# A change to a kernel

A Trainium2 kernel in Tile. Each change is traced through the code before it is run; then its result is given, and at the end why.

## The inputs

From the reference program:

~~~python
kernel_name = 'mk_adaln_d2_jaxref_r8_5f5e69'
~~~

The reference program's inputs, by name, type and shape:

~~~text
L0_attn_X: float32 [32, 256, 128]
L0_attn_W_q: float32 [128, 128]
L0_attn_W_k: float32 [128, 128]
L0_attn_W_v: float32 [128, 128]
L0_attn_b_q: float32 [128]
L0_attn_b_k: float32 [128]
L0_attn_b_v: float32 [128]
L0_ffn_w_gate: float32 [352, 128]
L0_ffn_w_up: float32 [352, 128]
L0_ffn_w_down: float32 [128, 352]
L0_c: float32 [32, 128]
L0_wmod: float32 [128, 768]
L1_attn_qkv_kernel: float32 [128, 384]
L1_attn_qkv_bias: float32 [1, 384]
L1_ffn_gate_w: float32 [8, 128]
L1_ffn_w1: float32 [8, 128, 704]
L1_ffn_w2: float32 [8, 704, 128]
L1_ffn_w3: float32 [8, 128, 704]
L1_c: float32 [32, 128]
L1_wmod: float32 [128, 768]
~~~

## The kernel

This version passes the check below. Parts that the changes do not touch are left out, as marked.

~~~python
import math
from collections import deque
from contextlib import ExitStack
import concourse.bass as bass
import concourse.tile as tile
from concourse import mybir
from concourse.masks import make_identity
from concourse._compat import with_exitstack
F32 = mybir.dt.float32
BF16 = mybir.dt.bfloat16
I32 = mybir.dt.int32
U32 = mybir.dt.uint32
# ... lines 13 to 15 left out
PSUM = bass.MemoryType.PSUM
P = 128
D = 128
TPG = 4
GT = TPG * P
# ... lines 21 to 27 left out
def adaln_two_layers(ctx: ExitStack, tc: tile.TileContext, ins, out: bass.AP):
    nc = tc.nc
    X = ins["L0_attn_X"].flatten_outer_dims()
    NTOK = X.shape[0]
    NG = NTOK // GT
    NB = ins["L0_c"].shape[0]
# ... lines 34 to 41 left out
    NP = len(PAIRS)
    ST, HALF = 256, 128
# ... lines 44 to 47 left out
    TOKEN, WEIGHT, RES, GATE, ROW = D, D + 1, D + 3, 2 * D + 3, 3 * D + 3
    NONE = 1 << 20
    HEADS, G, C = 16, 16, 8
    HPT = P // HEADS
    NPOS = HEADS * G
    SCALE0 = 1.0 / math.sqrt(D)
    SCALE1 = 1.0 / math.sqrt(2.0 * D)
    const = ctx.enter_context(tc.tile_pool(name="const", bufs=1))
    xpool = ctx.enter_context(tc.tile_pool(name="xres", bufs=1))
    ln = ctx.enter_context(tc.tile_pool(name="ln", bufs=3))
    dram = ctx.enter_context(tc.tile_pool(name="dram", bufs=1, space=bass.MemoryType.DRAM))
# ... lines 59 to 66 left out
    mps = mod_in.enter_context(tc.tile_pool(name="modps", bufs=2, space=PSUM))
# ... lines 68 to 75 left out
    c_sb = [mod_load(f"c{l}", ins[f"L{l}_c"], [NB, D]) for l in range(2)]
    wmod_sb = [mod_load(f"wmod{l}", ins[f"L{l}_wmod"], [D, 6 * D]) for l in range(2)]
    xg = []
    for g in range(NG):
        xg.append(xpool.tile([P, TPG, D], F32, tag=f"x{g}", name=f"x{g}"))
    def load_x(g):
        nc.sync.dma_start(xg[g], X[g * GT : (g + 1) * GT, :].rearrange("(i p) d -> p i d", p=P))
# ... lines 83 to 86 left out
    bq = raw_load("bq", ins["L0_attn_b_q"].unsqueeze(1), [D, 1])
    bk = raw_load("bk", ins["L0_attn_b_k"].unsqueeze(1), [D, 1])
# ... lines 89 to 92 left out
    for which in ("gate", "up"):
# ... lines 94 to 99 left out
    for g in range(3, NG):
# ... lines 101 to 103 left out
    slots = dram.tile([ROWS, ROW], F32, name="slots")
    ident = const.tile([P, P], F32, tag="ident", name="ident")
    make_identity(nc, ident)
# ... lines 107 to 109 left out
    for l in range(2):
        sc = mp.tile([NB, D], F32, tag=f"sc{l}", name=f"sc{l}")
        nc.scalar.activation(sc, c_sb[l], AF.Silu)
        pt = mps.tile([P, 512], F32, tag="mps", name=f"mps_t{l}")
        nc.tensor.transpose(pt[:, :NB], sc, ident[:NB, :NB])
        scT = mp.tile([D, NB], F32, tag=f"scT{l}", name=f"scT{l}")
        nc.vector.tensor_copy(scT, pt[:, :NB])
        pm = mps.tile([P, 512], F32, tag="mps", name=f"mps_m{l}")
        for k in range(6):
            nc.tensor.matmul(
                pm[:, k * NB : (k + 1) * NB],
# ... lines 121 to 125 left out
        m = const.tile([D, 6, NB], F32, tag=f"mod{l}", name=f"mod{l}")
        nc.vector.tensor_copy(m.rearrange("p k b -> p (k b)"), pm[:, : 6 * NB])
        for k in (1, 4):
            nc.vector.tensor_scalar_add(m[:, k, :], m[:, k, :], 1.0)
        for k in (2, 5):
            mag = mp.tile([D, NB], F32, tag=f"mag{l}{k}", name=f"mag{l}{k}")
            nc.scalar.activation(mag, m[:, k, :], AF.Abs)
            nc.vector.tensor_scalar_max(mag, mag, 0.25)
            sgn = mp.tile([D, NB], F32, tag=f"sgn{l}{k}", name=f"sgn{l}{k}")
            nc.vector.tensor_scalar(sgn, m[:, k, :], 0.0, 2.0, ALU.is_ge, ALU.mult)
            nc.vector.scalar_tensor_tensor(m[:, k, :], sgn, -1.0, mag, ALU.add, ALU.mult)
        modT.append(m)
    mod_in.close()
    def moments(g, tag):
        x = xg[g]
        st = ln.tile([P, TPG, 6], F32, tag="st", name=f"st{tag}{g}")
        mv = ln.tile([P, TPG, 2], F32, tag="mv", name=f"mv{tag}{g}")
        for i in range(TPG):
# ... lines 144 to 149 stand in the diff
        nmean = ln.tile([P, TPG], F32, tag=f"nmean{tag}", name=f"nmean{tag}{g}")
        nc.gpsimd.tensor_tensor(nmean, mv[:, :, 0], rstd, ALU.mult)
        nc.gpsimd.tensor_scalar(nmean, nmean, -1.0, None, ALU.mult)
        return nmean, rstd
    def scaled(g, tag, nmean, rstd):
        x = xg[g]
        xn = ln.tile([P, TPG, D], F32, tag="xn", name=f"xn{tag}{g}")
        for i in range(TPG):
            nc.scalar.activation(
                xn[:, i, :], x[:, i, :], AF.Identity, bias=nmean[:, i : i + 1], scale=rstd[:, i : i + 1]
            )
        return xn
    def transposed(ps, src):
        for i in range(TPG):
            nc.tensor.transpose(ps[:, i * P : (i + 1) * P], src(i), ident)
    def modulated(dst, ps, mod, k, g):
        for h in range(2):
            b = 2 * g + h
            nc.scalar.activation(
                dst[:, h * 256 : (h + 1) * 256],
                ps[:, h * 256 : (h + 1) * 256],
                AF.Identity,
                bias=mod[:, k, b : b + 1],
                scale=mod[:, k + 1, b : b + 1],
            )
    def gated(dst, src, mod, k, g):
        for h in range(2):
            b = 2 * g + h
            nc.scalar.activation(
                dst[:, h * 256 : (h + 1) * 256],
                src[:, h * 256 : (h + 1) * 256],
                AF.Copy,
                scale=mod[:, k, b : b + 1],
            )
    def spread(ps, col):
        nc.tensor.transpose(ps, col.to_broadcast([D, P]), ident)
    with ExitStack() as ph:
        wsb = ph.enter_context(tc.tile_pool(name="b_w", bufs=1))
        empty = wsb.tile([P, ROW], F32, tag="empty", name="empty")
        nc.gpsimd.memset(empty, 0.0)
        nc.gpsimd.memset(empty[:, TOKEN : TOKEN + 1].bitcast(I32), NONE)
        for n in range(NP):
            nc.sync.dma_start(
                slots[n * NTOK : n * NTOK + ST, :].rearrange("(p n) c -> p n c", p=P),
                empty.unsqueeze(1).to_broadcast([P, ST // P, ROW]),
            )
        one = ph.enter_context(tc.tile_pool(name="ab_one", bufs=1))
        sb2 = ph.enter_context(tc.tile_pool(name="ab_sb2", bufs=2))
        sb3 = ph.enter_context(tc.tile_pool(name="ab_sb3", bufs=3))
        sb4 = ph.enter_context(tc.tile_pool(name="ab_sb4", bufs=4))
        ps = ph.enter_context(tc.tile_pool(name="ab_ps", bufs=3, space=PSUM))
        ps_s = ph.enter_context(tc.tile_pool(name="a_ps_s", bufs=2, space=PSUM))
        ps_h = ph.enter_context(tc.tile_pool(name="b_ps_h", bufs=1, space=PSUM))
        ps_g = ph.enter_context(tc.tile_pool(name="b_ps_g", bufs=1, space=PSUM))
        ps_u = ph.enter_context(tc.tile_pool(name="b_ps_u", bufs=1, space=PSUM))
# ... lines 205 to 207 left out
        def stats(tag, g):
            kept["stats" + tag, g] = moments(g, tag)
        def norm(tag, g):
            kept["xn" + tag, g] = scaled(g, tag, *kept.pop(("stats" + tag, g)))
        def turn(tag, g, k):
            xn = kept.pop(("xn" + tag, g))
            pt = ps.tile([P, 512], F32, tag="ps", name=f"{tag}_xt{g}")
            transposed(pt, lambda i: xn[:, i, :])
            hT = sb2.tile([D, GT], F32, tag=f"hT{tag}", name=f"{tag}_hT{g}")
            modulated(hT, pt, modT[0], k, g)
            kept["hT" + tag, g] = hT
        def residual(tag, g):
            po = kept.pop(("po" + tag, g))
            xf = xg[g].rearrange("p i d -> p (i d)")
# ... lines 222 to 224 left out
            po = ps.tile([P, 512], F32, tag="ps", name=f"{tag}_po{g}")
            transposed(po, lambda i: oT[:, i * P : (i + 1) * P])
            kept["po" + tag, g] = po
        def a_qk(g):
            hT = kept.pop(("hTa", g))
            pq = ps.tile([P, 512], F32, tag="ps", name=f"a_pq{g}")
# ... lines 231 to 233 left out
            pk = ps.tile([P, 512], F32, tag="ps", name=f"a_pk{g}")
# ... lines 235 to 238 left out
        def a_v(g):
            hT = kept["hTa", g]
            pv = ps.tile([P, TPG, D], F32, tag="ps", name=f"a_pv{g}")
# ... lines 242 to 273 left out
        def a_ratio(g, h):
            p, sm = kept["p", g, h]
            rs = sb4.tile([P, 2], F32, tag="rs", name=f"a_rs{g}_{h}")
            nc.vector.reciprocal(rs, sm)
            kept["p", g, h] = p, rs
        def a_probs(g, h):
            p, rs = kept["p", g, h]
            nc.gpsimd.tensor_tensor(p, p, rs.unsqueeze(2).to_broadcast([P, 2, 256]), ALU.mult)
        def a_turn_probs(g, h):
            p, _ = kept.pop(("p", g, h))
            pt = ps.tile([P, 2, 256], F32, tag="ps", name=f"a_pt{g}_{h}")
# ... lines 285 to 293 left out
            av = ps.tile([P, 512], F32, tag="ps", name=f"a_av{g}")
# ... lines 295 to 308 left out
        def fp4_rounding(pool, src, sc, n, p, tag, name):
            F = FP4_BLOCK
# ... lines 311 to 313 left out
            xn = pool.tile([p, n, F], F32, tag=f"xn{tag}", name=f"qx{name}")
# ... lines 315 to 330 left out
        wT = {which: wsb.tile([D, HID0], F32, tag=f"w{which}T", name=f"w{which}T") for which in ("gate", "up")}
# ... lines 332 to 350 left out
                    pw = ps.tile([P, 512], F32, tag="ps", name=f"b_pwd{ci}")
# ... lines 352 to 354 left out
            pw = ps.tile([P, 512], F32, tag="ps", name=f"b_pw{which}")
# ... lines 356 to 360 left out
        def b_tokens(g):
            hT = kept.pop(("hTb", g))
# ... lines 363 to 375 left out
        def b_turn(g):
            hq = kept.pop(("hq", g))
            pt = ps.tile([P, 512], F32, tag="ps", name=f"b_qt{g}")
            transposed(pt, lambda i: hq[:, i, :])
            hT = sb2.tile([D, GT], F32, tag="hqT", name=f"b_hqT{g}")
# ... lines 381 to 383 left out
        def b_gate(g, i):
            hT = kept["hqT", g]
            pg = ps_g.tile([P, 512], F32, tag="g", name=f"b_pg{g}_{i}")
            nc.tensor.matmul(pg[:, :HID0], lhsT=hT[:, i * P : (i + 1) * P], rhs=wT["gate"], start=True, stop=True)
# ... lines 388 to 390 left out
        def b_up(g, i):
            hT = kept["hqT", g]
            pu = ps_u.tile([P, 512], F32, tag="u", name=f"b_pu{g}_{i}")
            nc.tensor.matmul(pu[:, :HID0], lhsT=hT[:, i * P : (i + 1) * P], rhs=wT["up"], start=True, stop=True)
            kept["pu", g, i] = pu
        def b_product(g, i):
            nc.vector.tensor_tensor(
                kept["hh", g][:, i, :], kept.pop(("sl", g, i)), kept.pop(("pu", g, i))[:, :HID0], ALU.mult
            )
        def b_scale_h(g):
            kept.pop(("hqT", g))
            kept["sch", g] = fp4_scale(sb2, by_block(kept["hh", g]), NH, P, "h", f"h{g}")
        def b_round_h(g, k):
            if k == 0:
                hh, sc = kept.pop(("hh", g)), kept.pop(("sch", g))
                kept["rh", g] = fp4_rounding(one, by_block(hh), sc, NH, P, "h", f"h{g}")
            made = next(kept["rh", g])
            if k == 2:
                kept["rh", g] = made
        def b_restore_h(g):
            hq2 = sb2.tile([P, TPG, HID0], F32, tag="hq2", name=f"b_hq2{g}")
            fp4_restored(by_block(hq2), *kept.pop(("rh", g)), NH, P)
            kept["hq2", g] = hq2
        def b_turn_h(g, ci):
            c0, cn = HCH[ci]
            if ci == 0:
                kept["hq2T", g] = one.tile([P, len(HCH), GT], F32, tag="hq2T", name=f"b_hq2T{g}")
            hq2 = kept["hq2", g]
            pt = ps.tile([P, 512], F32, tag="ps", name=f"b_pt{g}_{ci}")
            transposed(pt[:cn, :], lambda i: hq2[:, i, c0 : c0 + cn])
            nc.scalar.copy(kept["hq2T", g][:cn, ci, :], pt[:cn, :])
        def b_down(g):
            kept.pop(("hq2", g))
            hq2T = kept.pop(("hq2T", g))
            py = ps.tile([P, 512], F32, tag="ps", name=f"b_py{g}")
# ... lines 426 to 430 left out
            oT = one.tile([D, GT], F32, tag="oTb", name=f"b_oT{g}")
            gated(oT, py, modT[0], 5, g)
            kept["oTb", g] = oT
        period = [
            (4, a_scores, 0), (4, a_scores, 1), (4, a_max, 0), (4, a_max, 1), (4, a_exp, 0), (4, a_exp, 1),
            (3, back, "a"), (3, residual, "a"), (3, stats, "b"), (5, a_v), (5, a_v_bias), (5, a_qk), (1, b_turn),
            (4, a_ratio, 0), (4, a_ratio, 1), (4, a_probs, 0), (4, a_probs, 1), (2, b_round_x), (2, b_restore_x),
            (1, b_gate, 0), (1, b_up, 0), (-1, b_turn_h, 0), (-1, b_turn_h, 1), (6, stats, "a"), (3, norm, "b"),
# ... lines 439 to 444 left out
        def take(step, lead, of, *more):
            g = step + lead
            if 0 <= g < NG:
                if of in (stats, norm, turn, residual, back):
                    of(more[0], g, *more[1:])
                else:
                    of(g, *more)
        with tc.manual_schedule(
            engines={mybir.EngineType.PE, mybir.EngineType.DVE, mybir.EngineType.Activation, mybir.EngineType.Pool}
        ):
            for t in range(-6, NG + 1):
                for lead, *piece in period:
                    take(t, lead, *piece)
                for of, ahead in ((turn_weights, 4), (quantise_weights, 5)):
                    if 0 <= t + ahead < 3:
                        of(("gate", "up", "down")[t + ahead])
    raw_in.close()
    dw = ctx.enter_context(tc.tile_pool(name="r_one", bufs=1))
    r_sb2 = ctx.enter_context(tc.tile_pool(name="r_sb2", bufs=2))
    r_rows = ctx.enter_context(tc.tile_pool(name="r_rows", bufs=5))
    r_ps = ctx.enter_context(tc.tile_pool(name="r_ps", bufs=1, space=PSUM))
    with ExitStack() as ph:
# ... lines 467 to 472 stand in the diff
        ps_o = ph.enter_context(tc.tile_pool(name="c_ps_o", bufs=1, space=PSUM))
        wr = dw.tile([NEXP, D], F32, tag="wr", name="wr")
        nc.sync.dma_start(wr, ins["L1_ffn_gate_w"])
        pw = ps.tile([P, 512], F32, tag="ps", name="d_pwr")
        nc.tensor.transpose(pw[:, :NEXP], wr, ident[:NEXP, :NEXP])
        wrT = dw.tile([D, NEXP], F32, tag="wrT", name="wrT")
        nc.vector.tensor_copy(wrT, pw[:, :NEXP])
        E = ACTIVE
        BATCHES = [list(range(b, min(b + 3, NG - 1))) for b in range(0, NG - 1, 3)] + [[NG - 1]]
        EARLY = BATCHES[-3][-1]
        NT = max(map(len, BATCHES)) * TPG
        later = dw.tile([P, NT, E], F32, tag="later", name="later")
        for e in range(E):
            nc.gpsimd.memset(later[:, :, e : e + 1], float(E - 1 - e))
        nxt = dw.tile([P, NP], F32, tag="nxt", name="nxt")
        for n in range(NP):
            nc.gpsimd.memset(nxt[:, n : n + 1], float(n * NTOK))
        before_f = dw.tile([P, P], F32, tag="before_f", name="before_f")
        nc.gpsimd.memset(before_f, 1.0)
        nc.gpsimd.affine_select(
            out=before_f, in_=before_f, compare_op=ALU.is_gt, fill=0.0, base=0,
            pattern=[[1, P]], channel_multiplier=-1,
# ... lines 495 to 499 left out
        gates = {}
        for k in (2, 5):
            gates[k] = dram.tile([NB, D], F32, name=f"gates{k}")
            pw = ps.tile([P, 512], F32, tag="ps", name=f"d_pgate{k}")
            nc.tensor.transpose(pw[:NB, :D], modT[1][:, k, :], ident)
            gateT = dw.tile([NB, D], F32, tag=f"gateT{k}", name=f"gateT{k}")
            nc.vector.tensor_copy(gateT, pw[:NB, :D])
            nc.sync.dma_start(gates[k][:, :], gateT)
        ones_b = dw.tile([P, P], BF16, tag="ones_b", name="ones_b")
        nc.gpsimd.memset(ones_b, 1.0)
        L = 32
        HR = L // 2
        B = 64
        NQ = NPOS // B
        NB2 = TPG // 2
        NU = NB2 * 2 * 2
        NBK = NB2 * 2 * NQ
        SEEN = [[(3, 0, 4 * B), (0, 4 * B, B)], [(2, 0, 3 * B), (1, 3 * B, 2 * B)]]
        SEES = [[(0, B, 4 * B), (3, 0, B)], [(1, 0, 3 * B), (2, 3 * B, 2 * B)]]
        W = 5 * B
        assert L * B == 2 * 2 * 2 * NPOS and P == 2 * B == 4 * L
        identb = one.tile([P, P], BF16, tag="identb", name="identb")
        nc.vector.tensor_copy(identb, ident)
        def column(name, pattern):
            row = one.tile([P, P], F32, tag="row", name=f"row_{name}")
            dims = {f"d{n}": k for n, (_, k) in enumerate(pattern)}
            nc.gpsimd.iota(
                row.rearrange("p (" + " ".join(dims) + ") -> p " + " ".join(dims), **dims), pattern=pattern, base=0,
                channel_multiplier=0, allow_small_or_imprecise_dtypes=True,
            )
            pw = ps.tile([P, 512], F32, tag="ps", name=f"c_col_{name}")
            nc.tensor.transpose(pw[:, :P], row, ident)
            col = one.tile([P, 1], F32, tag=f"col_{name}", name=f"col_{name}")
            nc.vector.tensor_copy(col, pw[:, 0:1])
            return col
        posq = column("pos", [[0, 2], [1, B]])
        which_h = column("h", [[0, 4], [1, 2], [0, HR]])
        half = one.tile([P, 2], F32, tag="half", name="half")
        nc.vector.tensor_copy(half[:, 1:2], which_h)
        nc.vector.tensor_scalar(half[:, 0:1], which_h, -1.0, 1.0, ALU.mult, ALU.add)
        posk = one.tile([P, B], F32, tag="posk", name="posk")
        nc.gpsimd.iota(posk, pattern=[[1, B]], base=0, channel_multiplier=0, allow_small_or_imprecise_dtypes=True)
        mask_q = one.tile([P, 2, B], BF16, tag="mask_q", name="mask_q")
        for j in range(2):
            nc.vector.tensor_scalar(mask_q[:, j, :], posk, posq, MASKED, ALU.is_gt, ALU.mult)
        toks = []
        for i in range(2):
            t = one.tile([P, 3, G, L], F32, tag=f"tok{i}", name=f"tok{i}")
            nc.gpsimd.memset(t, 0.0)
            for col in (C, HR + C):
                nc.gpsimd.memset(t[:, 1:3, :, col : col + 1], 1.0)
# ... lines 551 to 566 stand in the diff
            j, h = divmod(i, 2)
            pq = ps.tile([P, 512], F32, tag="ps", name=f"c_pq{g}_{i}")
            nc.tensor.matmul(
                pq[:, : 3 * D], lhsT=m["hT"][:, i * P : (i + 1) * P], rhs=wqkv, start=True, stop=True
            )
            nc.vector.tensor_tensor(
                toks[j].rearrange("p t g c -> p g t c")[:, :, :, h * HR : h * HR + C], split(pq[:, : 3 * D]), split(bqkv), ALU.add
            )
        def c_rows(g, j, t):
            m = made[g]
            if t == 0:
                if j == 0:
                    m["q"] = sb3.tile([P, NB2, 2 * NPOS], F32, tag="q", name=f"c_q{g}")
# ... lines 580 to 587 stand in the diff
            for h in range(2):
                nc.scalar.activation(
                    qx[:, :, h, :], m["q"][:, j, :].rearrange("p (b n) -> p b n", n=B), AF.Copy, scale=half[:, h : h + 1]
                )
        def c_apart_k(g, j):
            m = made[g]
            kx = m["kx", j] = sb5.tile([P, 2 * NPOS, 2], F32, tag="kx", name=f"c_kx{g}_{j}")
            for h in range(2):
# ... lines 596 to 611 stand in the diff
                nc.tensor.transpose(pt[:, b, :], vx[:, at : at + P], ident)
            nc.scalar.copy(m["vT", j][:, NQ * e : NQ * (e + 1), :, :].rearrange("p j l c -> p j (l c)"), pt)
        def maxima(u):
            g, n = u
            j, e, sub = n // 4, n // 2 % 2, n % 2
            qx, k = made[g]["qx", j], made[g]["k", j]
            if n == 0:
                outs["mx", g] = sb2.tile([P, NU, 4, 5], F32, tag="mx", name=f"c_mx{g}")
            mx = outs["mx", g]
            s = [ps_s.tile([P, 2, 512], F32, tag="s", name=f"c_s{g}_{n}_{x}") for x in range(2)]
            for x, (b, at, w) in enumerate(SEEN[sub]):
                for lane in range(4):
                    rows = slice(lane * L, (lane + 1) * L)
                    nc.tensor.matmul(
                        s[lane // 2][:, lane % 2, at : at + w],
                        lhsT=qx[rows, NQ * e + b, :, :].rearrange("p h n -> p (h n)"),
                        rhs=k[rows, e * NPOS : e * NPOS + w], start=(x == 0), stop=False,
                    )
            for lane in range(4):
                to = s[lane // 2][:, lane % 2, 0:W].rearrange("p (b n) -> p b n", n=B)
                nc.tensor.matmul(
                    to[:, 3:5, :] if sub == 0 else to[:, 2:5:2, :], lhsT=identb, rhs=mask_q, start=False, stop=True,
                )
            for x in range(2):
                nc.vector.tensor_reduce(
                    mx[:, n, 2 * x : 2 * x + 2, :],
                    s[x][:, :, 0:W].rearrange("p l (b n) -> p l b n", n=B),
                    AX.X, ALU.max, negate=True,
                )
        def gather_maxima(g):
            mx = outs.pop(("mx", g)).rearrange("p (u s) l b -> p s u l b", s=2)
            m = sb2.tile([P, 4, NU // 2, NQ], F32, tag="m", name=f"c_m{g}")
            to = lambda b: m.rearrange("p l u b -> p b u l")[:, b, :, :]
            nc.vector.tensor_reduce(to(3), mx[:, 0, :, :, 0:4], AX.X, ALU.min)
            nc.vector.tensor_copy(to(0), mx[:, 0, :, :, 4])
            nc.vector.tensor_reduce(to(2), mx[:, 1, :, :, 0:3], AX.X, ALU.min)
            nc.vector.tensor_tensor(to(1), mx[:, 1, :, :, 3], mx[:, 1, :, :, 4], ALU.min)
# ... lines 649 to 657 stand in the diff
                for h in range(2):
                    row = lane * L + h * HR + C
                    nc.sync.dma_start(
                        q[row : row + 1, :, :], mT[lane * NBK : (lane + 1) * NBK, h * B : (h + 1) * B]
                    )
        def probs(u):
            g, n = u
            j, e, sub = n // 4, n // 2 % 2, n % 2
            q, kx = made[g]["q"][:, j, :], made[g]["kx", j].rearrange("p n h -> p (n h)")
            s = [ps_s.tile([P, 2, 512], F32, tag="s", name=f"c_t{g}_{n}_{x}") for x in range(2)]
            for x, (b, at, w) in enumerate(SEES[sub]):
                for lane in range(4):
                    rows = slice(lane * L, (lane + 1) * L)
                    nc.tensor.matmul(
                        s[lane // 2][:, lane % 2, at : at + w],
                        lhsT=kx[rows, (NQ * e + b) * P : (NQ * e + b + 1) * P],
                        rhs=q[rows, (e + 1) * NPOS - w : (e + 1) * NPOS], start=(x == 0), stop=(x == 1),
                    )
            p = []
            for x in range(2):
                t = sb5.tile([P, 2, 6 * B], F32, tag="p", name=f"c_p{g}_{n}_{x}")
                nc.scalar.activation(t[:, :, 0:W], s[x][:, :, 0:W], AF.Exp, scale=SCALE1)
                diagonal = t.rearrange("p l (b n) -> p (l b) n", n=B)[:, 0::3, :] if sub else t[:, :, 0 : 2 * B]
                nc.gpsimd.affine_select(
                    out=diagonal, in_=diagonal, compare_op=ALU.is_ge, fill=0.0, base=1,
                    pattern=[[0, 4], [2, B]] if sub else [[0, 2], [0, 2], [2, B]], channel_multiplier=-1,
# ... lines 684 to 686 left out
        def values(u, p):
            g, n = u
            j, e, sub = n // 4, n // 2 % 2, n % 2
            v = made[g]["vT", j]
            if n % 4 == 0:
                outs["po"] = ps_o.tile([P, 512], F32, tag="po", name=f"c_po{g}_{j}")
            po = outs["po"]
            for x, (b, at, w) in enumerate(SEES[sub]):
                for lane in range(4):
                    rows = slice(lane * L, (lane + 1) * L)
                    nc.tensor.matmul(
                        po[rows, (e + 1) * NPOS - w : (e + 1) * NPOS], lhsT=v[:, NQ * e + b, lane, :],
                        rhs=p[lane // 2][:, lane % 2, at : at + w], start=(sub == 0 and x == 0), stop=(sub == 1 and x == 1),
                    )
            if n % 4 == 3:
                if j == 0:
                    outs["o", g] = r_sb2.tile([P, NB2, G, L], F32, tag="o", name=f"c_o{g}")
                nc.vector.transpose(outs["o", g][:, j, :, :], po.rearrange("p (r g) -> p g r", g=G))
        def c_ratio(g):
            made.pop(g)
            o = outs.pop(("o", g)).rearrange("p j g (h c) -> p j g h c", h=2)
            rs = r_sb2.tile([P, NB2, G, 2], F32, tag="rs", name=f"c_rs{g}")
            nc.vector.reciprocal(
# ... lines 710 to 726 stand in the diff
            )
        def c_add(g):
            nc.gpsimd.tensor_tensor(xg[g], xg[g], outs.pop(("a", g))[0], ALU.add)
        toward, batch_of = {}, {}
# ... lines 731 to 751 stand in the diff
            transposed(pt, lambda i: m["xn"][:, i, :])
            m["hT"] = dw.tile([D, GT], F32, tag="hT", name=f"d_hT{g}")
            modulated(m["hT"], pt, modT[1], 3, g)
        def d_logits(g):
            m = toward[g]
            n = batch_of[g].index(g)
            if n == 0:
                outs["lg"] = r_sb2.tile([P, NT, E], F32, tag="lg", name=f"d_lg{g}")
            pl = r_ps.tile([P, TPG, E], F32, tag="ps", name=f"d_pl{g}")
            for i in range(TPG):
                nc.tensor.matmul(
                    pl[:, i, :], lhsT=m["hT"][:, i * P : (i + 1) * P], rhs=wrT[:, :E], start=True, stop=True
                )
            m["lg"] = outs["lg"]
            nc.scalar.copy(outs["lg"][:, n * TPG : (n + 1) * TPG, :], pl)
        def d_back(g):
            m = toward[g]
            pt = r_ps.tile([P, TPG, D], F32, tag="ps", name=f"d_ht{g}")
            for i in range(TPG):
                nc.tensor.transpose(pt[:, i, :], m["hT"][:, i * P : (i + 1) * P], ident)
            nc.scalar.copy(m["rows"][:, :, 0:D], pt)
# ... lines 773 to 775 left out
        def d_probs(g):
            m = toward[g]
            nt = len(batch_of[g]) * TPG
            m["per"] = per = lambda a: a.to_broadcast([P, nt, E])
# ... lines 780 to 785 left out
        def d_rank(g):
            m = toward[g]
# ... lines 788 to 790 left out
            nc.vector.tensor_tensor(pr, pr, m["per"](z), ALU.mult)
# ... lines 792 to 798 left out
        def d_choose(g):
            m = toward[g]
            sel, cw, tot = small(g, "sel", E), small(g, "cw", E), small(g, "tot", 1)
            nc.vector.tensor_scalar(sel, m["rank"], 1.5, None, ALU.is_lt)
            nc.vector.tensor_tensor(cw, sel, m["pr"], ALU.mult)
            nc.vector.tensor_reduce(tot, cw, AX.X, ALU.add)
            nc.vector.reciprocal(tot, tot)
            nc.vector.tensor_tensor(cw, cw, m["per"](tot), ALU.mult)
            m["sel"], m["cw"] = sel, cw
        def d_pair(g):
            m = toward[g]
# ... lines 810 to 812 left out
            for e in range(E - 1):
                k = E - 1 - e
                to = slice(n, n + k)
                first = lambda a: a[:, :, e : e + 1].to_broadcast([P, nt, k])
                nc.vector.tensor_tensor(pair[:, :, to], sel[:, :, e + 1 :], first(sel), ALU.mult)
                nc.vector.tensor_tensor(wa[:, :, to], pair[:, :, to], first(cw), ALU.mult)
                nc.vector.tensor_tensor(wb[:, :, to], pair[:, :, to], cw[:, :, e + 1 :], ALU.mult)
# ... lines 820 to 823 left out
        def d_count(g):
# ... lines 825 to 833 left out
            pn = r_ps.tile([P, NT + 1, NP], F32, tag="ps", name=f"d_pn{g}")
# ... lines 835 to 843 left out
            at = m["at"] = r_sb2.tile([P, NT + 1, NP], F32, tag="at", name=f"d_at{g}")
# ... lines 845 to 848 left out
        def d_place(g):
# ... lines 850 to 859 left out
        def d_scatter(g, k):
# ... lines 861 to 863 left out
            else:
                n, i = divmod(k, TPG)
                put = nc.gpsimd.indirect_dma_start(
# ... lines 867 to 882 left out
        def row_const(name, shape, values):
            t = consts[name] = dw.tile(shape, F32, tag=f"t_{name}", name=f"t_{name}")
            flat = t.rearrange("o a b -> o (a b)")
            for n, x in enumerate(values):
# ... lines 887 to 890 left out
        NMOST = max(n for n, _ in KINDS)
        number = dw.tile([1, NMOST], F32, tag="t_number", name="t_number")
        nc.gpsimd.iota(
            number, pattern=[[1, NMOST]], base=0, channel_multiplier=0, allow_small_or_imprecise_dtypes=True
# ... lines 895 to 901 left out
        def tables(kind):
            nt, width = KINDS[kind]
            t = lambda n, shape, ty=F32: (one if kind else dw).tile([1] + shape, ty, tag=f"t_{n}{kind}", name=f"t_{n}{kind}")
            full, whole = t("full", [NP]), t("whole", [NP], I32)
            nc.vector.scalar_tensor_tensor(
                full, nxt[0:1, :], float(width - 1) if kind == 2 else 0.0, region, ALU.add, ALU.subtract
            )
            nc.vector.tensor_copy(whole, full)
            nc.vector.tensor_scalar(whole, whole, width.bit_length() - 1, None, ALU.arith_shift_right)
            nc.vector.tensor_copy(full, whole)
            if kind > 0:
                nc.vector.scalar_tensor_tensor(full, done, float(-(ST // width)), full, ALU.mult, ALU.add)
            tri, begin = t("tri", [NP, NP]), t("begin", [NP])
            nc.vector.tensor_tensor(tri, earlier, full.unsqueeze(1).to_broadcast([1, NP, NP]), ALU.mult)
            nc.vector.tensor_reduce(begin, tri, AX.X, ALU.add)
            off, last = t("off", [NP]), t("last", [NP])
            nc.vector.scalar_tensor_tensor(off, begin, float(-width), region, ALU.mult, ALU.add)
            if kind > 0:
                nc.vector.scalar_tensor_tensor(off, done, float(ST), off, ALU.mult, ALU.add)
            nc.vector.scalar_tensor_tensor(last, nxt[0:1, :], float(-width), region, ALU.add, ALU.max)
            nc.vector.tensor_tensor(coef[:, 0, :], off[:, 1:], off[:, : NP - 1], ALU.subtract)
            nc.vector.tensor_tensor(coef[:, 3, :], last[:, 1:], last[:, : NP - 1], ALU.subtract)
            past, part, to = t("past", [nt, NP - 1]), t("part", [nt, 4, NP - 1]), t("to", [nt, 4])
            nc.vector.tensor_tensor(
                past, number[:, :nt].unsqueeze(2).to_broadcast([1, nt, NP - 1]),
                begin[:, 1:].unsqueeze(1).to_broadcast([1, nt, NP - 1]), ALU.is_ge,
            )
            nc.vector.tensor_tensor(
                part, past.unsqueeze(2).to_broadcast([1, nt, 4, NP - 1]),
                coef.unsqueeze(1).to_broadcast([1, nt, 4, NP - 1]), ALU.mult,
            )
            nc.vector.tensor_reduce(to, part, AX.X, ALU.add)
            nc.vector.tensor_scalar(to[:, :, 0], to[:, :, 0], off[:, 0:1], None, ALU.add)
            nc.vector.scalar_tensor_tensor(to[:, :, 0], number[:, :nt], float(width), to[:, :, 0], ALU.mult, ALU.add)
            nc.vector.tensor_scalar(to[:, :, 3], to[:, :, 3], last[:, 0:1], None, ALU.add)
            nc.vector.tensor_tensor(to[:, :, 0], to[:, :, 0], to[:, :, 3], ALU.min)
            nc.vector.tensor_scalar(to[:, :, 2], to[:, :, 2], 1.0, None, ALU.add)
            told[kind] = t("told", [nt, 4], I32)
            nc.vector.tensor_copy(told[kind], to)
            if kind < 2:
                more = t("more", [NP])
                nc.vector.tensor_scalar(more, begin, -1.0, float(nt), ALU.mult, ALU.add)
                nc.vector.tensor_scalar(more, more, 0.0, None, ALU.max)
                nc.vector.tensor_tensor(more, more, full, ALU.min)
                nc.vector.tensor_tensor(done, done, more, ALU.add)
        LAG = NU + 2
        BEHIND = 2
# ... lines 949 to 986 stand in the diff
                if 0 <= g < NG:
                    piece(g, *more)
        with tc.manual_schedule(
            engines={mybir.EngineType.PE, mybir.EngineType.DVE, mybir.EngineType.Activation, mybir.EngineType.Pool}
        ):
            for n in range(-2 * NU, 0):
                pieces(n, 0)
                pieces(n, 1)
            units = [(g, n) for g in range(NG) for n in range(NU)]
            ready = deque()
# ... lines 997 to 1010 stand in the diff
            for n in range(len(units) + LAG + BEHIND, (NG + 5) * NU + 4):
                for k in range(2):
                    for lead, piece, more in beside[n % NU][k]:
                        g = n // NU + lead
                        if 0 <= g < NG and piece(g, *more) is not False:
                            yield
    with ExitStack() as ph:
        one = ph.enter_context(tc.tile_pool(name="d_one", bufs=1))
        sb2 = ph.enter_context(tc.tile_pool(name="d_sb2", bufs=2))
        sb3 = ph.enter_context(tc.tile_pool(name="d_sb3", bufs=3))
        sb4 = ph.enter_context(tc.tile_pool(name="d_sb4", bufs=4))
        ps = ph.enter_context(tc.tile_pool(name="d_ps", bufs=1, space=PSUM))
        ps_g = ph.enter_context(tc.tile_pool(name="d_ps_g", bufs=2, space=PSUM))
        ps_u = ph.enter_context(tc.tile_pool(name="d_ps_u", bufs=2, space=PSUM))
        ps_y = ph.enter_context(tc.tile_pool(name="d_ps_y", bufs=1, space=PSUM))
        parts = []
        for c in range(NCH):
# ... lines 1028 to 1036 left out
        never = "made on the chip from counts of tokens, within these bounds for any counts"
# ... lines 1038 to 1046 left out
        def load(n):
            st = width(n)
            r = value(n, 0, ROWS - st)
            sl = sb4.tile([P, ST // P, ROW], F32, tag="slot", name=f"d_slot{n}")[:, : st // P, :]
            get = nc.sync.dma_start(sl, slots[bass.ds(r, st), :].rearrange("(b p) c -> p b c", p=P))
            if n < FIRST:
                tc.add_manual_dep(
                    get.ins, outs["last early"].ins.name,
                    mybir.DependencyInfo(mybir.DependencyClass.Sync, mybir.DependencyReason.DATA),
                    reason="rows of the early groups",
# ... lines 1057 to 1081 left out
        def turn(n):
            sl, st = loaded[n][0], width(n)
            pt = ps.tile([P, ST], F32, tag="ps", name=f"d_st{n}")[:, :st]
            for b in range(st // P):
                nc.tensor.transpose(pt[:, b * P : (b + 1) * P], sl[:, b, 0:D], ident)
            hT = sb2.tile([D, ST], F32, tag="sT", name=f"d_sT{n}")[:, :st]
            nc.vector.tensor_copy(hT, pt)
            turned[n] = hT
        def tile_of(n):
            sl, wg, wu, wd = loaded.pop(n)
            hT = turned.pop(n)
            st = width(n)
# ... lines 1094 to 1178 left out
~~~

## The check

Each version is built for the chip and then run in the instruction-level simulator with its race detector on. The run must end, and the outputs must be finite and agree with the reference within bounds. A version can fail by a data race, a semaphore race, a deadlock, NaN or inf, wrong values, a read of memory that it has not written, or a refusal by the build. The simulator fills memory that was never written with NaN and refuses most reads of bytes that still belong to an earlier tile. Tile gives a tile its slot at its first write; tiles of one tag take their slots in the order in which the code first writes them, while other ready work may be reordered; a deadlock over slots is found when the kernel is built.

## Change 1, to the kernel above

~~~diff
--- before.py
+++ after.py
@@ -144,6 +144,8 @@
             nc.vector.bn_stats(st[:, i, :], x[:, i, :])
         for i in range(TPG):
             nc.vector.bn_aggr(mv[:, i, :], st[:, i, :])
+        return scales(mv, g, tag)
+    def scales(mv, g, tag):
         rstd = ln.tile([P, TPG], F32, tag=f"rstd{tag}", name=f"rstd{tag}{g}")
         nc.gpsimd.tensor_scalar(rstd, mv[:, :, 1], LN_EPS, None, ALU.add)
         nc.gpsimd.tensor_tensor(rstd, rstd, mhalf, ALU.pow)
@@ -467,6 +469,7 @@
         one = ph.enter_context(tc.tile_pool(name="c_one", bufs=1))
         sb2 = ph.enter_context(tc.tile_pool(name="c_sb2", bufs=2))
         sb3 = ph.enter_context(tc.tile_pool(name="c_sb3", bufs=3))
+        sb4 = ph.enter_context(tc.tile_pool(name="c_sb4", bufs=4))
         sb5 = ph.enter_context(tc.tile_pool(name="c_sb5", bufs=5))
         ps = r_ps
         ps_s = ph.enter_context(tc.tile_pool(name="c_ps_s", bufs=3, space=PSUM))
@@ -551,16 +554,34 @@
             toks.append(t)
         made, outs = {}, {}
         split = lambda a: a.rearrange("p (g t c) -> p g t c", g=G, t=3)
-        def c_start(g):
-            made[g] = {"stats": moments(g, "c")}
-        def c_norm(g):
-            m = made[g]
-            m["xn"] = scaled(g, "c", *m["stats"])
+        def moments_half(m, g, tag, h):
+            x = xg[g]
+            if h == 0:
+                m["mv"] = ln.tile([P, TPG, 2], F32, tag=f"mv{tag}", name=f"mv{tag}{g}")
+            st = ln.tile([P, 2, 6], F32, tag=f"st{tag}", name=f"st{tag}{g}_{h}")
+            for i in range(2):
+                nc.vector.bn_stats(st[:, i, :], x[:, 2 * h + i, :])
+            for i in range(2):
+                nc.vector.bn_aggr(m["mv"][:, 2 * h + i, :], st[:, i, :])
+            if h == 1:
+                m["stats"] = scales(m.pop("mv"), g, tag)
+        def scaled_half(m, g, tag, h):
+            nmean, rstd = m["stats"]
+            if h == 0:
+                m["xn"] = ln.tile([P, TPG, D], F32, tag="xn", name=f"xn{tag}{g}")
+            for i in range(2 * h, 2 * h + 2):
+                nc.scalar.activation(
+                    m["xn"][:, i, :], xg[g][:, i, :], AF.Identity, bias=nmean[:, i : i + 1], scale=rstd[:, i : i + 1]
+                )
+        def c_start(g, h):
+            moments_half(made.setdefault(g, {}), g, "c", h)
+        def c_norm(g, h):
+            scaled_half(made[g], g, "c", h)
         def c_turn(g):
             m = made[g]
             pt = ps.tile([P, 512], F32, tag="ps", name=f"c_xt{g}")
             transposed(pt, lambda i: m["xn"][:, i, :])
-            m["hT"] = one.tile([D, GT], F32, tag="hT", name=f"c_hT{g}")
+            m["hT"] = sb2.tile([D, GT], F32, tag="hT", name=f"c_hT{g}")
             modulated(m["hT"], pt, modT[1], 0, g)
         def c_qkv(g, i):
             m = made[g]
@@ -580,8 +601,7 @@
                 to = m["q"][:, j, :]
             else:
                 to = m["kv"[t - 1], j] = sb2.tile([P, 2 * NPOS], F32, tag="kv"[t - 1], name=f"c_{'kv'[t - 1]}{g}_{j}")
-            to = to.rearrange("p (g r) -> p g r", g=G) if t == 2 else to.rearrange("p (r g) -> p g r", g=G)
-            nc.vector.transpose(to, toks[j][:, t, :, :])
+            nc.vector.transpose(to.rearrange("p (r g) -> p g r", g=G), toks[j][:, t, :, :])
         def c_apart_q(g, j):
             m = made[g]
             qx = m["qx", j] = sb2.tile([P, 2 * NQ, 2, B], F32, tag="qx", name=f"c_qx{g}_{j}")
@@ -596,16 +616,14 @@
                 nc.gpsimd.tensor_scalar(kx[:, :, h], m["k", j], half[:, h : h + 1], None, ALU.mult)
         def c_apart_v(g, j):
             m = made[g]
-            vx = m["vx", j] = sb2.tile([P, 2 * HR, G, 2], F32, tag="vx", name=f"c_vx{g}_{j}")
+            vx = m["vx", j] = sb2.tile([P, 2 * NPOS, 2], F32, tag="vx", name=f"c_vx{g}_{j}")
             for h in range(2):
-                nc.scalar.activation(
-                    vx[:, :, :, h], m["v", j].rearrange("p (g r) -> p r g", g=G), AF.Copy, scale=half[:, h : h + 1]
-                )
+                nc.scalar.activation(vx[:, :, h], m["v", j], AF.Copy, scale=half[:, h : h + 1])
         def c_v(g, j, e):
             m = made[g]
             if e == 0:
-                m["vT", j] = sb5.tile([P, 2 * NQ, 4, L], F32, tag="vT", name=f"c_vT{g}_{j}")
-            vx = m["vx", j].rearrange("p r g h -> p (r g h)")
+                m["vT", j] = sb4.tile([P, 2 * NQ, 4, L], F32, tag="vT", name=f"c_vT{g}_{j}")
+            vx = m["vx", j].rearrange("p n h -> p (n h)")
             pt = ps.tile([P, NQ, P], F32, tag="ps", name=f"c_pv{g}_{j}_{e}")
             for b in range(NQ):
                 at = (NQ * e + b) * P
@@ -649,9 +667,11 @@
             outs["m", g] = m
         def spread_maxima(g):
             m = outs.pop(("m", g))
+            pt = outs["pm", g] = ps.tile([P, 512], F32, tag="ps", name=f"c_pm{g}")
+            nc.tensor.transpose(pt[: 4 * NBK, :P], m.rearrange("p l u b -> p (l u b)"), ident)
+        def place_maxima(g):
+            pt = outs.pop(("pm", g))
             q = made[g]["q"].rearrange("p j (b n) -> p (j b) n", n=B)
-            pt = ps.tile([P, 512], F32, tag="ps", name=f"c_pm{g}")
-            nc.tensor.transpose(pt[: 4 * NBK, :P], m.rearrange("p l u b -> p (l u b)"), ident)
             mT = sb2.tile([4 * NBK, P], F32, tag="mT", name=f"c_mT{g}")
             nc.vector.tensor_copy(mT, pt[: 4 * NBK, :P])
             for lane in range(4):
@@ -710,17 +730,20 @@
                 rs.rearrange("p j g h -> p (j g) h"), o.rearrange("p j g h c -> p (j g) h c")[:, :, :, C]
             )
             a = dw.tile([P, TPG, D], F32, tag="a", name=f"c_a{g}")
-            for h in range(2):
-                nc.vector.tensor_tensor(
-                    a.rearrange("p (j h) (g c) -> p h j g c", h=2, c=C)[:, h, :, :, :], o[:, :, :, h, 0:C],
-                    rs[:, :, :, h : h + 1].to_broadcast([P, NB2, G, C]), ALU.mult,
-                )
             gate = dw.tile([P, 2, D], F32, tag="gate", name=f"c_gate{g}")
             for h in range(2):
                 nc.sync.dma_start(gate[:, h, :], gates[2][2 * g + h : 2 * g + h + 1, :].to_broadcast([P, D]))
-            outs["a", g] = a, gate
+            outs["a", g] = a, gate, o, rs
+            c_share(g, 0)
+        def c_share(g, h):
+            a, _, o, rs = outs["a", g]
+            nc.vector.tensor_tensor(
+                a.rearrange("p (j h) (g c) -> p h j g c", h=2, c=C)[:, h, :, :, :], o[:, :, :, h, 0:C],
+                rs[:, :, :, h : h + 1].to_broadcast([P, NB2, G, C]), ALU.mult,
+            )
         def c_gate(g):
-            a, gate = outs["a", g]
+            c_share(g, 1)
+            a, gate, *_ = outs["a", g]
             per_batch = a.rearrange("p (b i) d -> p b i d", b=2)
             nc.vector.tensor_tensor(
                 per_batch, per_batch, gate.unsqueeze(2).to_broadcast([P, 2, TPG // 2, D]), ALU.mult
@@ -731,21 +754,24 @@
         for groups in BATCHES:
             for g in groups:
                 batch_of[g] = groups
-        def d_start(g):
-            toward[g] = {"stats": moments(g, "d")}
-            rows = toward[g]["rows"] = r_rows.tile([P, TPG, ROW], F32, tag="rows", name=f"d_rows{g}")
-            nc.gpsimd.iota(
-                rows[:, :, TOKEN : TOKEN + 1].bitcast(I32), pattern=[[P, TPG], [0, 1]], base=g * GT,
-                channel_multiplier=1,
-            )
-            nc.gpsimd.tensor_copy(rows[:, :, RES : RES + D], xg[g])
-            for h in range(2):
-                nc.sync.dma_start(
-                    rows[:, 2 * h : 2 * h + 2, GATE : GATE + D],
-                    gates[5][2 * g + h : 2 * g + h + 1, :].unsqueeze(1).to_broadcast([P, 2, D]),
-                )
-        def d_norm(g):
-            toward[g]["xn"] = scaled(g, "d", *toward[g]["stats"])
+        def d_start(g, h):
+            m = toward.setdefault(g, {})
+            moments_half(m, g, "d", h)
+            if h == 0:
+                rows = m["rows"] = r_rows.tile([P, TPG, ROW], F32, tag="rows", name=f"d_rows{g}")
+                nc.gpsimd.iota(
+                    rows[:, :, TOKEN : TOKEN + 1].bitcast(I32), pattern=[[P, TPG], [0, 1]], base=g * GT,
+                    channel_multiplier=1,
+                )
+                for h in range(2):
+                    nc.sync.dma_start(
+                        rows[:, 2 * h : 2 * h + 2, GATE : GATE + D],
+                        gates[5][2 * g + h : 2 * g + h + 1, :].unsqueeze(1).to_broadcast([P, 2, D]),
+                    )
+        def d_keep(g):
+            nc.gpsimd.tensor_copy(toward[g]["rows"][:, :, RES : RES + D], xg[g])
+        def d_norm(g, h):
+            scaled_half(toward[g], g, "d", h)
         def d_turn(g):
             m = toward[g]
             pt = r_ps.tile([P, 512], F32, tag="ps", name=f"d_xt{g}")
@@ -949,38 +975,42 @@
         beside = [[[], []] for _ in range(NU)]
         def put(n, k, lead, piece, *more):
             beside[n][k].append((lead, piece, more))
-        put(0, 0, -1, gather_maxima)
-        put(0, 1, -1, spread_maxima)
-        put(1, 1, 2, c_start)
-        put(3, 1, 2, c_norm)
-        put(1, 0, 1, c_turn)
+        for h in range(2):
+            put(h, 0, 2, c_start, h)
+            put(5 + 2 * h, 1, 2, c_norm, h)
+        put(0, 0, 1, c_turn)
         for i in range(TPG):
-            put((2 + 2 * i) % NU, 0, 1 - (2 + 2 * i) // NU, c_qkv, i)
+            put((2 + 2 * i) % NU, 1, 1 - (2 + 2 * i) // NU, c_qkv, i)
         for j in range(NB2):
             for n, k, piece, more in (
-                (5, 1, c_rows, (0,)), (6, 1, c_rows, (1,)), (6, 1, c_apart_q, ()), (7, 0, c_rows, (2,)),
-                (7, 1, c_apart_k, ()), (7 + j, 1, c_apart_v, ()), (9, 1, c_v, (0,)), (12 - j, 1, c_v, (1,)),
+                (5, 0, c_rows, (0,)), (6, 1, c_apart_q, ()), (7, 0, c_rows, (1,)), (8, 1, c_apart_k, ()),
+                (10, 0, c_rows, (2,)), (12, 1, c_apart_v, ()), (13, 1, c_v, (0,)), (15, 1, c_v, (1,)),
             ):
                 n += 4 * j
                 put(n % NU, k, 1 - n // NU, piece, j, *more)
-        put(3, 1, -2, c_ratio)
-        put(4, 0, -2, c_gate)
-        put(4, 1, -2, c_add)
-        put(6, 1, -2, d_start)
-        put(0, 1, -3, d_norm)
-        put(2, 1, -3, d_turn)
-        put(4, 1, -3, d_logits)
-        put(5, 1, -3, d_back)
+        put(0, 0, -1, gather_maxima)
+        put(1, 0, -1, spread_maxima)
+        put(1, 0, -1, place_maxima)
+        put(4, 0, -2, c_ratio)
+        put(5, 0, -2, c_gate)
+        put(5, 1, -2, c_add)
+        for h in range(2):
+            put(6 + h, 0, -2, d_start, h)
+            put(1 + 2 * h, 1, -3, d_norm, h)
+        put(2, 1, -3, d_keep)
+        put(4, 0, -3, d_turn)
+        put(6, 0, -3, d_logits)
+        put(2, 0, -4, d_back)
         last_of = lambda piece: lambda g, *more: piece(g, *more) if g == batch_of[g][-1] else False
         for n, k, lead, piece in (
-            (4, 1, -3, d_probs), (5, 1, -3, d_rank), (6, 1, -3, d_choose), (7, 1, -3, d_pair),
-            (1, 0, -4, d_count), (2, 1, -4, d_place),
+            (1, 0, -4, d_probs), (2, 0, -4, d_rank), (3, 0, -4, d_choose), (4, 0, -4, d_pair),
+            (5, 0, -4, d_count), (6, 0, -4, d_place),
         ):
             put(n, k, lead, last_of(piece))
         for k in range(NT):
-            put((3 + k) % NU, 1, -4 - (3 + k) // NU, last_of(d_scatter), k)
-        put(5, 1, -4, lambda g: tables(0) if g == EARLY else tables(1) if g == NG - 1 else False)
-        put(6, 1, -4, lambda g: tables(2) if g == NG - 1 else False)
+            put((7 + k) % NU, 1, -4 - (7 + k) // NU, last_of(d_scatter), k)
+        put(6, 1, -4, lambda g: tables(0) if g == EARLY else tables(1) if g == NG - 1 else False)
+        put(7, 0, -4, lambda g: tables(2) if g == NG - 1 else False)
         def pieces(n, k):
             for lead, piece, more in beside[n % NU][k]:
                 g = n // NU + lead
@@ -997,14 +1027,11 @@
             for n in range(len(units) + LAG + BEHIND):
                 if n < len(units):
                     maxima(units[n])
-                early = n % 2 == 1 or n >= len(units) + LAG
-                if early and len(ready) >= min(BEHIND, len(units) + LAG + BEHIND - n):
+                if len(ready) >= min(BEHIND, len(units) + LAG + BEHIND - n):
                     values(*ready.popleft())
                 pieces(n, 0)
                 if LAG <= n < len(units) + LAG:
                     ready.append((units[n - LAG], probs(units[n - LAG])))
-                if not early and len(ready) > BEHIND:
-                    values(*ready.popleft())
                 pieces(n, 1)
             assert not ready
         def remaining():
~~~

### Trace

1. Hunks in order.
- `moments` ends in the new `scales(mv, g, tag)`.
- Pool `c_sb4` is added.
- `moments_half`/`scaled_half` are added, with `ln` tags `mvc`, `stc`, `mvd`, `std`. `c_start`/`c_norm` take h. c `hT` moves from `one` to `sb2`.
- `c_rows` writes v in (r g) order. `vx` becomes [P, 512, 2]. `vT` moves from 5 to 4 slots.
- `spread_maxima` is split, and `place_maxima` is new.
- `c_ratio` is split by `c_share`.
- `d_start` is halved, `d_keep` is new, `d_norm` is halved.
- The `put` table is rewritten.
- `values` always pops before `pieces(n, 0)`.

2. Names. `scales` is defined after `moments` but beside it, and both are called only later. It returns `nmean, rstd`. `moments_half` fills `m["mv"]` columns 0,1 at h=0 and 2,3 at h=1, then calls `scales`. All four columns are written before `tensor_scalar(rstd, mv[:, :, 1], ...)`. `scaled_half` writes columns 0,1 then 2,3 of `xn`. Complete.

3. Clock. NB2=2, NU=8, NQ=4, LAG=10. A piece at slot n0 with lead d runs for group g at step 8(g-d)+n0. Relative to 8g: `c_start` -16, -15; `c_norm` -11, -9; `c_turn` -8; `c_qkv` -6, -4, -2, 0 (k=1). For j=0: rows0 -3, apart_q -2, rows1 -1, apart_k 0, rows2 2, apart_v 4, `c_v` 5 and 7. For j=1, each is 4 later. g=0 begins at step -16, which is where the preliminary loop starts.

4. Does a later group overwrite `toks` before v is taken? `toks[0]` gets group g+1 at 2 with k=1, and rows2 of j=0 is at 2 with k=0, earlier. `toks[1]` gets g+1 at 6 with k=1, and rows2 of j=1 is at 6 with k=0. First use: i=1 at -4 precedes rows0 at -3, and i=3 at 0 precedes rows0 of j=1 at 1. Program order holds in all four places.

5. Are operands ready for `maxima`? Units 0..3 at steps 0..3 need qx (-2) and k (-1) of j=0. Units 4..7 need 2 and 3. qx with two slots is refilled at 6, after the last read at 3. k is refilled at 7, after reads at 3 and at `c_apart_k` 0. Ready and not clobbered.

6. v layout. Before, v was stored (g r) and read as (r g). Now the transpose writes `to.rearrange("p (r g) -> p g r")`, and vx[:, n, h] copies n=(r g). r has 32 values and g has 16, so 512 = 2*NPOS. Flattened (n h) equals the old (r g h), so the bytes transposed in `c_v` are identical.

7. `vT` with four slots: j=0 of successive groups starts at 5, 13, 21, and j=1 at 9, 17. The tile begun at 21 takes the slot of 5. `probs` of unit m is at 10+m. `values` pops at 12+m, so j=0 is read at 12..15. 21 is later. For j=1: reads 16..19, slot retaken at 25. `kx` with five slots: 0 is retaken at 20, read until 13. `vx`: 4 is retaken at 12, read until 7. q with three slots: -3 is retaken at 21, read until 17. No slot is wanted while a read lies behind it.

8. The queue `ready`. Step 10 appends one. Step 11 has length 1, no pop, and appends. Step 12 pops unit 0. With one unit left and two new `p` tiles, four of five slots are live. At the tail, n=8NG+10 has threshold min(2,2) and pops. n=8NG+11 has threshold 1 and pops. The assert holds.

9. PSUM: `ps_s` 3x2 banks, `ps_o` 1, `r_ps` 1, making 8, unchanged. Can `outs["pm", g]`, kept across pieces in the single `ps` slot, deadlock? Spread and place are adjacent in slot (1,0), with nothing between them, so the copy to `mT` precedes any next user of the slot. The DMA into q is emitted at 9 and `probs` begins at 10. `gather_maxima` at 8 follows unit 7 at 7.

10. Attention tail. `c_ratio` 20 follows `values` of unit 7 at 19. `c_share(g,0)` runs there, and `c_share(g,1)` at 21 precedes the gate multiply. `o` has two slots: 15 is retaken at 31. `a` is last read by `c_add` at 21, then rewritten at 28. `made.pop(g)` at 20 follows every `made[g]` reader. `c_add` pops element [0] of the longer tuple, still `a`.

11. Router. `d_start` 22, 23 follows `c_add` 21. `d_norm` 25, 27; `d_keep` 26; `d_turn` 28; `d_logits` 30; `d_back` 34. `dw` hT is written at 28, read until 34, and retaken at 36. Probs at 33 follows logits at 30, while the next batch opens `lg` at 38. `xn` has three slots and short lives for both tags.

12. Do the rows survive until the later scatter? For a batch ending at L, scatter k is at 8L+39+k. Rows of L-2 are finished by 8L+42, and L+3 needs the slot at 8L+46. L-1 is done at 46 and its slot is wanted at 54. L is done at 50, wanted at 62. `d_keep` and `d_back` of L (26, 34) precede 39. All fields whose writers are printed are written first.

13. Which pieces of NG-1 cross into `remaining()`, starting at 8NG+12, where `one`, `sb2` and `ps` are rebound? `c_ratio` lands at 8NG-8+20 = 8NG+12, formerly 8NG+11. It uses `r_sb2` and `dw`, both still open. Everything using c pools ends by step 11 relative. The last scatter is 8NG+34, below the bound 8NG+44. `tables` at 38/39 follows `d_place` 38 k=0, so `nxt` is settled unless unseen lines change it elsewhere. The last batch and the one before it interleave scatters with the same offsets as before.

14. How the last phase draws from `remaining()` relative to `load` is left out. More pieces are now drawn there. Nothing printed shows a table or `outs["last early"]` fetched before being made.

15. Space in the c phase: hT +2 KiB, vT -4 KiB, small `ln` tags about 0.6 KiB. Net shrink there, and under 1 KiB growth elsewhere. Engines: `d_keep` is Pool on SBUF only. The v copy is ScalarE in SBUF. `place_maxima` reads PSUM on VectorE, which the Trainium skill allows (PSUM page).

16. Weighing: no printed access fails. The riskiest is the single-slot `pm` tile held across two pieces, closed by the adjacent `put(1, 0, -1, spread_maxima)` and `put(1, 0, -1, place_maxima)`. Next is the four-slot `vT`, closed by 21 against 15. The residual doubt is the unseen pacing of step 14. The forecast is a pass.

Verdict before the run: it passes the check (chance of passing: 83 in 100).

### Result

The version passed the check. It also gave the right result on a Trainium2 chip.

## Why change 1 passed

A near version deadlocked:

~~~text
DeadlockException: Deadlock detected!
Tile c_gate1_5568 (needed by I-5569, InstDMACopy from kernel.py::735) is waiting for a slot of tag 'gate' of pool 'r_one' (bufs=1); all of that tag's slots are held by c_gate0_5091.
Tile c_pq0_3_4272 (needed by I-4273, InstMatmult from kernel.py::590) is waiting for a slot of tag 'ps' of pool 'r_ps' (bufs=1); all of that tag's slots are held by c_xt1_4264.
Tile c_hT1_4269 (needed by I-4270, InstActivation from kernel.py::170) is waiting for a slot of tag 'hT' of pool 'c_one' (bufs=1); all of that tag's slots are held by c_hT0_4206.
If the tiles on a line above must be live at the same time, raise bufs= for their tag or give some of them another tag.
[cut]
~~~

From that version to this one:

~~~diff
--- before.py
+++ after.py
@@ -582,5 +582,5 @@
             pt = ps.tile([P, 512], F32, tag="ps", name=f"c_xt{g}")
             transposed(pt, lambda i: m["xn"][:, i, :])
-            m["hT"] = one.tile([D, GT], F32, tag="hT", name=f"c_hT{g}")
+            m["hT"] = sb2.tile([D, GT], F32, tag="hT", name=f"c_hT{g}")
             modulated(m["hT"], pt, modT[1], 0, g)
         def c_qkv(g, i):
~~~

The kernel is most easily broken at the c `hT` tile. `put(0, 0, 1, c_turn)` runs `c_turn(g+1)` at step 8g, k=0. For i=3, the `c_qkv` line gives slot 0, lead 0, k=1, so `c_qkv(g, 3)` comes later in that same step. Hence `hT` of g+1 is written while `hT` of g still has a reader ahead.

The near version has `one.tile` and one slot, and its message names the cycle:
- `c_hT1` waits for `c_hT0`, whose last reader is the matmul into `c_pq0_3`.
- `c_pq0_3` waits for the only `ps` slot, held by `c_xt1`.
- `c_xt1` is freed only after `modulated` has written `c_hT1`.

`m["hT"] = sb2.tile(...)` breaks the cycle. With two slots, the slot of g is wanted again at 8g+8, after its last read at 8g. The `gate` line of the message (`c_gate1` waiting for `c_gate0`) is likely downstream: in code order they are eight steps apart, and the reader of `c_gate0` is queued behind the stall.

The rule comes from the message: tiles live at the same time need enough slots for their tag. The order comes from the code. The near version gave no program; this one passed on the chip as well.

The trace in hindsight. The forecast was right, but no step tested the deciding tile. Step 3 had both numbers, `c_turn` -8 (0 for g+1) and `c_qkv` 0 (k=1), without setting them together, and step 15 counted `hT` only as bytes. Step 16 is false in its ranking: "The riskiest is the single-slot `pm` tile". Its copy is emitted directly after its transpose, while c `hT` spans eight steps, overlaps its successor and deadlocks with one slot. The other step and slot counts hold on recount, including `vT` 21 against 15, `kx` 20 against 13 and rows 46 against 42. Step 14 rested on left-out lines; the result settles that doubt for this version.

To carry over. When a change reschedules pieces of a software pipeline, compare each tile's last read with the next write of its tag, down to the order within one step. If the next tile is written first, check that the tag has a second slot, above all where a single PSUM slot is held by the instruction that waits.
